# A change to a kernel

A Trainium2 kernel in raw Bass. Each change is traced through the code before it is run; then its result is given, and at the end why.

## The inputs

From the reference program:

~~~python
kernel_name = 'mk_prb_d2_jaxref_r8_60b62a'
~~~

The reference program's inputs, by name, type and shape:

~~~text
L0_attn_hidden_states: float32 [8, 512, 128]
L0_attn_wq: float32 [128, 128]
L0_attn_bq: float32 [128]
L0_attn_wk: float32 [128, 128]
L0_attn_bk: float32 [128]
L0_attn_wv: float32 [128, 128]
L0_attn_bv: float32 [128]
L0_attn_wo: float32 [128, 128]
L0_attn_bo: float32 [128]
L0_ffn_w_router: float32 [128, 8]
L0_ffn_w1: float32 [8, 128, 512]
L0_ffn_b1: float32 [8, 512]
L0_ffn_w2: float32 [8, 512, 128]
L0_ffn_b2: float32 [8, 128]
L1_attn_g1: float32 [128]
L1_attn_Wq: float32 [1024, 128]
L1_attn_Wkv: float32 [128, 128]
L1_attn_Wout: float32 [128, 1024]
L1_attn_g2: float32 [128]
L1_ffn_w_gate: int32 [384, 128]
L1_ffn_w_up: int32 [384, 128]
L1_ffn_w_down: int32 [128, 384]
~~~

## The kernel

This version passes the check below. Parts that the changes do not touch are left out, as marked.

~~~python
from contextlib import ExitStack
import concourse.bass as bass
from concourse import mybir
ALU = mybir.AluOpType
ACT = mybir.ActivationFunctionType
AX = mybir.AxisListType
F32 = mybir.dt.float32
F32R = mybir.dt.float32r
BF16 = mybir.dt.bfloat16
I32 = mybir.dt.int32
U32 = mybir.dt.uint32
P = 128
B = 8
T = 512
E = 128
NT = T // P
# ... lines 17 to 20 left out
HG = 4
G = H0 // HG
# ... lines 23 to 25 left out
BAND = [(0, 384, 0, 128), (0, 512, 0, 0), (0, 512, 1, 0), (128, 384, 1, 0)]
BAND_T = [(0, 384, 0), (0, 512, 384), (0, 512, 896), (128, 384, 1408)]
# ... lines 28 to 30 left out
FC = F0 // P
TT = B * NT
TURN_B = 4
TURNS_B = -(-(TT + NE - 1) // TURN_B)
NS = TURNS_B * TURN_B
# ... lines 36 to 39 left out
H1, D1 = 16, 64
NP = H1 // 2
QB, PB = 3, 4
QSCALE1, NORM_EPS, ROOT_SCALE = 16.0, 1e-12, 4.0
HID = 384
HC = HID // P
DEQUANT = 1.0 / 127.0
DR, AR = 3, 2
PER_N = dict(n_full=11, n_free=11, own=6, var=1, veps=1, rstd=1, xn=1, xcopied=1, halved=8, parted=8,
             k_dma0=16 * HG, k_dma1=16 * HG, k_dma2=16 * HG, k_dma3=16 * HG, lg=1, lge=1, gate=1)
PER_L = dict(d_full=17, d_free=17, own=1, mcol=1)
# ... lines 51 to 61 stand in the diff
N_SORT = 9
class Signal:
    def __init__(self, ctx, nc, phase, name, per):
        self.name = f"{phase}_{name}"
        self.sem = ctx.enter_context(nc.semaphore(self.name))
        self.most = 0
        self.per, self.credit, self.n = per, CREDITED.get(name, 0), 0
    def add(self, k):
        self.n += k
        self.most = max(self.most, self.n)
        return k
    def restart(self):
        self.n = 0
    def at(self, b, k):
        return b * self.per + (k + self.credit)
class Ring:
    def __init__(self, full, free, slots):
        self.full, self.free, self.slots = full, free, slots
        self.number = {}
    def fillable(self, b, what):
        n = self.number.setdefault(what, len(self.number))
        return self.free.at(b, max(n - len(self.slots) + 1, 0))
    def slot(self, what):
        return self.slots[self.number[what] % len(self.slots)]
    def filled(self, b, what):
        return self.full.at(b, self.number[what] + 1)
    def before(self, b, what):
        return self.free.at(b, self.number[what])
    def emptied(self, b, what, before=0):
        return self.free.at(b, max(self.number[what] + 1 - before, 0))
def two_layers(nc, x, wq, bq, wk, bk, wv, bv, wo, bo, w_router, w1, b1, w2, b2,
# ... lines 93 to 95 left out
    with ExitStack() as ctx:
# ... lines 97 to 100 left out
        banks_d = [ctx.enter_context(nc.psum_tensor(f"ring_d{n}", [P, T], F32)) for n in range(DR)]
        gather = ctx.enter_context(nc.psum_tensor("gather", [P, T], F32))
# ... lines 103 to 108 left out
        wq_rep, wk_rep = sb("wq_rep", [P, G, HG, 4, D0]), sb("wk_rep", [P, G, HG, 4, D0])
# ... lines 110 to 118 left out
        ident = sb("ident", [P, P])
# ... lines 120 to 131 left out
        xn, xn_t = sb("xn", [P, NT, E]), sb("xn_t", [P, T])
        stats, mv = sb("stats", [P, NT, 6]), sb("mv", [P, NT, 2])
        veps, rstd = sb("veps", [P, NT]), sb("rstd", [P, NT])
        exponents = sb("exponents", [P, NT + H1])
        full, hi = sb("full", [P, T]), sb("hi", [P, T], F32R)
        k_rows, q_rows = sb("k_rows", [P, G, T], F32R), sb("q_rows", [P, G, T], F32R)
        q_max = sb("q_max", [P, 2, T], F32R)
        rows = sb("rows", [P, H0, T], F32R)
# ... lines 140 to 143 left out
        arena = sb("arena", [P, 16384])
        o_raw, o_t = sb("o_raw", [P, T]), sb("o_t", [P, T])
        rden = sb("rden", [P, NT, HG])
        o_n, acc = sb("o_n", [P, NT, E]), sb("acc", [P, NT, E])
# ... lines 148 to 150 left out
        ksum, klen = sb("ksum", [P, NT]), sb("klen", [P, NT])
        k_stack = k_rows[:, 0:2, :]
        q_sum, q_len, q_rn = sb("q_sum", [P, H1]), sb("q_len", [P, H1]), sb("q_rn", [P, H1])
        probs = arena[:, 0:8 * 2 * HALF0].rearrange("p (h n) -> p h n", h=8)
# ... lines 155 to 162 left out
        x_t = arena[:, b_at + 1536:b_at + 1792].rearrange("p (u t) -> p u t", u=2)
        y_out = arena[:, b_at + 1792:b_at + 2304].rearrange("p (u e) -> p u e", u=TURN_B)
        tile_expert = arena[:, b_at + 2304:b_at + 2304 + NS + 2].bitcast(I32)
        assert b_at + 2304 + NS + 2 <= 16384
        at_place = rows[:, 0:TT * P // T, :].rearrange("p h (a c) -> p (h a) c", c=P)
        spare = rows[:, TT * P // T:, :].rearrange("p h t -> p (h t)")
        parts = spare[:, 0:2 * TT * NS].rearrange("p (t a s) -> p t a s", t=TT, a=2)
        tile_steps, tile_rows = parts[:, :, 0, :], parts[:, :, 1, :]
# ... lines 171 to 183 stand in the diff
        spare = v_aug[:].rearrange("p j h d -> p (j h d)")
        spread_made = spare[:, 0:NP * P].rearrange("p (n d) -> p n d", n=NP)
        v1 = spare[:, 0:NT * D1].rearrange("p (j d) -> p j d", j=NT)
        h1 = spare[:, 256:1792].rearrange("p (c t) -> p c t", c=HC)
        fin = o_t[:].rearrange("p (i e) -> p i e", i=NT)
        rsum = m_cols[:].rearrange("p i h r -> p (i h r)")
        rsum_rows = q_max[:, 0, :]
# ... lines 191 to 196 left out
        ones, before, steps = sort_view(P), sort_view(P), sort_view(TT)
# ... lines 198 to 236 left out
        SB, SR, SC = signals("B", PER_B), signals("R", PER_R), signals("C", PER_C)
        def credit(eng, *names):
            for n in names:
                eng.sem_inc(n.sem, n.credit)
        def phase_end(eng, n):
            eng.drain().then_inc(s_phase, 1)
# ... lines 243 to 248 stand in the diff
        @block.tensor
        def _(pe):
            pe.wait_ge(s_pool, N_POOL)
            def mm(out, lhs, rhs, start=True, stop=True):
                return pe.matmul(out, lhs, rhs, start=start, stop=stop, skip_group_check=True)
            def turn(slot, tile_of, n=NT):
                return [pe.transpose(slot[:, i * P:(i + 1) * P], tile_of(i), ident[:]) for i in range(n)][-1]
            pe.wait_ge(s_set, N_SETUP)
            credit(pe, SA["pv"])
            def turn_x0(b):
                N = SN["N"]
                SN["n_full"].restart()
                pe.wait_ge(SN["xn"].sem, SN["xn"].at(b, 1))
                pe.wait_ge(N.free.sem, N.fillable(b, "xn.T"))
                turn(N.slot("xn.T"), lambda i: xn[:, i, :]).then_inc(N.full.sem, N.full.add(1))
            def project(b, which, g, w):
                N = SN["N"]
# ... lines 266 to 268 left out
            def project_v(b):
                N = SN["N"]
# ... lines 271 to 273 left out
            def route(b):
                N = SN["N"]
# ... lines 276 to 278 left out
            def score_rows(s, t, b, g, i, heads):
                D = s["D"]
                if i == 0 and heads[0] == 0:
                    pe.wait_ge(SN["parted"].sem, SN["parted"].at(b, 2 * g + 2))
                    pe.wait_ge(SN["k_dma"][g].sem, SN["k_dma"][g].at(b, 16 * HG))
                first, many, _, _ = BAND[i]
# ... lines 285 to 291 left out
                pe.wait_ge(D.free.sem, D.fillable(t, ("q_max", g)))
                turn(D.slot(("q_max", g)), lambda i: m_cols[:, i].rearrange("p h r -> p (h r)")).then_inc(D.full.sem, D.full.add(1))
            def attend(b, last):
                s = SA
                D, A = s["D"], s["A"]
                for name in ("d_full", "a_full", "pv"):
                    s[name].restart()
                def score_cols(g, h, half):
                    pe.wait_ge(A.free.sem, A.fillable(b, ("probs", HG * g + h, half)))
                    sl = A.slot(("probs", HG * g + h, half))
                    for j in (2 * half, 2 * half + 1):
                        first, many, at = BAND_T[j]
                        at += 128 if half == 0 else -HALF0
                        ins = mm(sl[:, at:at + many], rows[:, HG * g + h, j * P:(j + 1) * P],
                                 q_max[:, g % 2, first:first + many])
                    ins.then_inc(A.full.sem, A.full.add(1))
                def values(g, js):
                    if js[0] == PV_ORDER[0]:
                        pe.wait_ge(s["masked"].sem, s["masked"].at(b, 2 * HG * (g + 1)))
                        pe.wait_ge(s["g_free"].sem, s["g_free"].at(b, g))
                        pe.wait_ge(SN["n_free"].sem, SN["N"].emptied(b, "v"))
                    for j in js:
                        first, many, at = BAND_T[j]
# ... lines 315 to 319 left out
                        ins.then_inc(s["pv"].sem, s["pv"].add(1))
                def turn_out(g):
                    pe.wait_ge(s["g_free"].sem, s["g_free"].at(b, g + 1))
# ... lines 323 to 328 left out
                        pe.wait_ge(s["q_max"].sem, s["q_max"].at(b, g))
# ... lines 330 to 337 left out
                                pe.wait_ge(s["q_max"].sem, s["q_max"].at(b, g))
# ... lines 339 to 357 left out
                        pe.wait_ge(D.free.sem, D.before(b, ("q_max", 0)))
# ... lines 359 to 405 left out
            def up(b, u):
                pe.wait_ge(s["xt_free"].sem, s["xt_free"].at(b, u + 1))
                pe.wait_ge(s["staged"].sem, s["staged"].at(b, u - 1))
                for c in range(FC):
                    ins = mm(hidden_bank(u, c), staged[:, u, 0:F0].rearrange("p (f c) -> p c f", c=FC)[:, c], x_t[:, u % 2])
                    if (c + 1) % (FC // 2) == 0:
                        ins.then_inc(s["h_full"].sem, s["h_full"].add(1))
            def down(b, u):
                pe.wait_ge(s["h_free"].sem, s["h_free"].at(b, u + 1))
                pe.wait_ge(s["y_free"].sem, s["y_free"].at(b, max(u - 1, 0)))
                for c in range(FC):
                    ins = mm(y_bank(u), hidden[:, u % 2, c],
# ... lines 418 to 442 left out
            def turn_x(b, behind=True):
                s = SR
                R = s["R"]
                if behind:
                    pe.wait_ge(SC["a_free"].sem, SC["A"].emptied(b - 1, ("probs", NP - 1, 2)))
# ... lines 448 to 451 left out
            def project_kv(b):
                R = SR["R"]
                pe.wait_ge(R.free.sem, R.emptied(b, "xa.T"))
                pe.wait_ge(R.free.sem, R.fillable(b, "k|v"))
                sl = R.slot("k|v")
# ... lines 457 to 461 left out
            def first_q(b):
                R = SR["R"]
                for n in range(2):
                    pe.wait_ge(R.free.sem, R.fillable(b, ("q", n)))
                    q_of(n, R.slot(("q", n))).then_inc(R.full.sem, R.full.add(1))
            def turn_k(b):
# ... lines 468 to 477 stand in the diff
                for name in ("d_full", "a_full", "pv"):
                    s[name].restart()
                if not last:
                    SR["r_full"].restart()
                def project_q(n):
                    pe.wait_ge(D.free.sem, D.fillable(b, ("q", n)))
                    q_of(n, D.slot(("q", n))).then_inc(D.full.sem, D.full.add(1))
                def gate_up(c):
                    pe.wait_ge(A.free.sem, A.fillable(b, ("gu", c)))
                    sl = A.slot(("gu", c))
                    [mm(sl[:, n * T:(n + 1) * T], wffn[:, n, c * P:(c + 1) * P], xn_t[:])
# ... lines 489 to 519 stand in the diff
                    pe.wait_ge(D.free.sem, D.fillable(b, ("o", n)))
                    sl = D.slot(("o", n))
                    [mm(sl[D1 * c:D1 * c + D1, j * P:T], v1[:, j, :], p_of(n, c, j), start=(j == 0), stop=(j == NT - 1))
                     for j in range(NT) for c in range(2)][-1].then_inc(D.full.sem, D.full.add(1))
                def sums1(m):
                    if m == 0:
                        pe.wait_ge(s["g_free"].sem, s["g_free"].at(b, 0))
                    for j in range(NT):
                        for h in range(HG):
# ... lines 529 to 544 stand in the diff
                        values1(n - 1)
                        if n % 2 == 0:
                            sums1(n // 2 - 1)
                values1(NP - 1)
                if not last:
                    turn_x(b + 1)
                sums1(NP // 2 - 1)
                pe.wait_ge(s["h1"].sem, s["h1"].at(b, HC))
                pe.wait_ge(D.free.sem, D.fillable(b, "ffn"))
                sl = D.slot("ffn")
# ... lines 555 to 563 left out
                pe.wait_ge(s["g_free"].sem, s["g_free"].at(b, 1))
                pe.wait_ge(s["inverted"].sem, s["inverted"].at(b, 1))
                spread_sums(0)
                spread_sums(1)
                for n in range(NP):
                    if n + 2 < NP:
                        spread_sums(n + 2)
                    pe.wait_ge(D.free.sem, D.emptied(b, ("1/sum", n)))
                    ins = [mm(gather[:, i * P:(i + 1) * P], o1[:, n, i * P:(i + 1) * P], wout1_sb[:, n, :],
                              start=(n == 0 and i == 0), stop=(n == NP - 1)) for i in range(NT)][-1]
                    if n == NP - 1:
# ... lines 575 to 584 stand in the diff
            attend(B - 1, last=True)
        @block.sync
        def _(sp):
            def first(dst, src):
                sp.dma_start(dst, src, allow_slow_non_contiguous=True).then_inc(s_first, 16)
                n_first[0] += 1
            def later(dst, src):
                sp.dma_start(dst, src, allow_slow_non_contiguous=True).then_inc(s_later, 16)
# ... lines 593 to 608 left out
                sp.wait_ge(s["parted"].sem, s["parted"].at(b, 2 * g + 1))
# ... lines 610 to 654 left out
                sp.wait_ge(s["fin"].sem, s["fin"].at(b, 1))
                sp.dma_start(out_d[bass.ds(b, 1)].rearrange("o p i e -> (o p) i e"), fin).then_inc(s["stored"].sem, s["stored"].add(16))
            sp.wait_ge(s["stored"].sem, 16 * B + 1)
        @block.gpsimd
        def _(pool):
# ... lines 660 to 684 left out
                pool.wait_ge(s["var"].sem, s["var"].at(b, k))
                apart(pool)
                pool.tensor_scalar(veps[:], mv[:, :, 1], EPS, None, ALU.add).then_inc(s["veps"].sem, s["veps"].add(1))
                pool.wait_ge(s["veps"].sem, s["veps"].at(b, k))
                pool.tensor_tensor(rstd[:], veps[:], exponents[:, 0:NT], ALU.pow).then_inc(s["rstd"].sem, s["rstd"].add(1))
# ... lines 690 to 696 left out
                pool.wait_ge(s["xn"].sem, s["xn"].at(b, 1))
                pool.tensor_copy(xn_all[:, bass.ds(b * NT, NT), :], xn[:]).then_inc(s["xcopied"].sem, s["xcopied"].add(1))
# ... lines 699 to 703 left out
                        pool.wait_ge(s["A"].free.sem, s["A"].emptied(b, ("probs", h, half)))
# ... lines 705 to 710 left out
                            pattern=[[0, 2], [-1 if half == 0 else 1, P]], channel_multiplier=1 if half == 0 else -1).then_inc(s["masked"].sem, s["masked"].add(1))
# ... lines 712 to 764 left out
                pool.tensor_copy(tokens_now[:], turn).then_inc(SB["turn"].sem, SB["turn"].add(1))
# ... lines 766 to 771 left out
            pool.wait_ge(SB["turn"].sem, SB["turn"].at(0, 1))
# ... lines 773 to 781 left out
                    pool.wait_ge(SB["turn"].sem, SB["turn"].at(b, 1))
# ... lines 783 to 794 left out
                pool.wait_ge(s["added"].sem, s["added"].at(b, 0))
# ... lines 796 to 805 left out
                pool.wait_ge(s["sums"].sem, s["sums"].at(b, k))
                pool.tensor_tensor(q_len[:, 0:2 * NT], q_sum[:, 0:2 * NT], exponents[:, NT:3 * NT],
                                   ALU.pow).then_inc(s["lens"].sem, s["lens"].add(1))
            def k_length(b):
                s = SR
                pool.wait_ge(s["sums"].sem, s["sums"].at(b, 1))
                pool.tensor_tensor(klen[:], ksum[:], exponents[:, NT:2 * NT], ALU.pow).then_inc(s["lens"].sem, s["lens"].add(1))
            def attend(b, last):
                s = SC
                for name in ("veps", "rstd", "lens", "masked"):
                    s[name].restart()
                for name in () if last else ("veps", "rstd", "lens"):
                    SR[name].restart()
                for n in range(NP):
# ... lines 820 to 826 stand in the diff
                            v = arena[:, at + lo:at + lo + 2 * gap].rearrange("p (j t) -> p j t", j=2)[:, :, 0:P]
                            ins = pool.affine_select(out=v, in_=v, compare_op=ALU.is_ge, fill=0.0, base=0,
                                                     pattern=[[0, 2], [1, P]], channel_multiplier=-1)
                        ins.then_inc(s["masked"].sem, s["masked"].add(1))
# ... lines 831 to 852 left out
        def _(act):
# ... lines 854 to 862 left out
            def x_turned0(b):
                N = SN["N"]
# ... lines 865 to 867 left out
            def halve(b, which, g, col, scale):
                s = SN
                N = s["N"]
                act.wait_ge(N.full.sem, N.filled(b, (which, g)))
                act.wait_ge(s["parted"].sem, s["parted"].at(b, 2 * g + (which == "q")))
                sl = N.slot((which, g))
# ... lines 874 to 882 left out
            def attend(b, last):
                s = SA
                A = s["A"]
# ... lines 886 to 888 left out
                    act.wait_ge(s["pv"].sem, s["pv"].at(b, g + 1))
                    if g:
                        act.wait_ge(s["D"].full.sem, s["D"].filled(b, ("o.T", g - 1)))
                    act.activation(o_raw[:], gather[:], ACT.Copy).then_inc(s["g_free"].sem, s["g_free"].add(1))
                for g in range(G):
                    ahead = g + 2 < G or not last
                    b_ahead = b + (g + 2) // G
                    for i in range(HG):
                        h = HG * g + i
                        for half in range(2):
                            act.wait_ge(A.full.sem, A.filled(b, ("probs", h, half)))
                            sl = A.slot(("probs", h, half))
                            if half == 0:
                                act.wait_ge(s["pv"].sem, s["pv"].at(b, max(g - 1, 0)))
# ... lines 903 to 930 left out
            with act.Fori(0, TURNS_B) as b:
                for u in range(TURN_B):
                    act.wait_ge(s["y_full"].sem, s["y_full"].at(b, max(u - 2 + 1, 0)))
                    for c in range(FC):
                        if c % (FC // 2) == 0:
                            act.wait_ge(s["h_full"].sem, s["h_full"].at(b, 2 * u + c // (FC // 2) + 1))
                        ins = act.activation(hidden[:, u % 2, c], hidden_bank(u, c), ACT.Relu,
# ... lines 938 to 941 left out
            def move_x(b):
                s = SR
                s["moved"].restart()
                act.wait_ge(s["r_full"].sem, s["R"].filled(b, "xn.T"))
                act.activation(xn_t[:], s["R"].slot("xn.T"), ACT.Copy).then_inc(s["moved"].sem, s["moved"].add(1))
            def move_kv(b):
                s = SR
                act.wait_ge(s["r_full"].sem, s["R"].filled(b, "k|v"))
                kv = tiles(s["R"].slot("k|v"))
                act.activation(v1, kv[:, :, D1:2 * D1], ACT.Copy)
                act.activation(kf, kv[:, :, 0:D1], ACT.Copy)
# ... lines 953 to 961 stand in the diff
                for n in range(2):
                    act.wait_ge(s["r_full"].sem, s["R"].filled(b, ("q", n)))
                    if n:
                        act.wait_ge(s["sums"].sem, s["sums"].at(b, 2))
                    act.activation(q_sq.rearrange("p g d -> p (g d)"), s["R"].slot(("q", n)),
                                   ACT.Square).then_inc(s["squared"].sem, s["squared"].add(1))
            def attend(b, last):
                s = SC
                D, A = s["D"], s["A"]
                s["a_free"].restart()
                s["squared"].restart()
                def squares(n):
                    act.wait_ge(D.full.sem, D.filled(b, ("q", n)))
                    if n == 2:
                        act.wait_ge(SR["sums"].sem, SR["sums"].at(b, 3))
                    else:
                        act.wait_ge(s["sums"].sem, s["sums"].at(b, n - 2))
                    act.activation(q_sq.rearrange("p g d -> p (g d)"), D.slot(("q", n))[:],
                                   ACT.Square).then_inc(s["squared"].sem, s["squared"].add(1))
                def gate_up(c):
                    act.wait_ge(A.full.sem, A.filled(b, ("gu", c)))
                    sl = A.slot(("gu", c))
                    act.wait_ge(s["h1"].sem, s["h1"].at(b, max(c - 1, 0)))
                    act.activation(gu[:, c % 2, 0, :], sl[:, 0:T], ACT.Tanh, scale=0.5)
# ... lines 986 to 1008 stand in the diff
                    move_x(b + 1)
# ... lines 1010 to 1019 stand in the diff
        @block.vector
        def _(dve):
            def setup(ins):
                ins.then_inc(s_set, 1)
# ... lines 1024 to 1028 left out
            def row_stats(s, src, b):
                for i in range(NT):
                    ins = dve.bn_stats(stats[:, i, :], src(i))
                ins.then_inc(s["own"].sem, s["own"].add(1))
                dve.wait_ge(s["own"].sem, s["own"].at(b, s["own"].n))
                apart(dve)
                for i in range(NT):
                    ins = dve.bn_aggr(mv[:, i, :], stats[:, i, :])
                ins.then_inc(s["var"].sem, s["var"].add(1))
            def row_apply(s, k, src, dst, b):
                dve.wait_ge(s["rstd"].sem, s["rstd"].at(b, k))
                dve.wait_ge(s["var"].sem, s["var"].at(b, k))
                for i in range(NT):
                    ins = dve.tensor_scalar(dst[:, i, :], src(i), mv[:, i, 0:1], rstd[:, i:i + 1], ALU.subtract, ALU.mult)
# ... lines 1043 to 1054 left out
                dve.wait_ge(s["xcopied"].sem, s["xcopied"].at(b, 0))
                row_apply(s, 1, lambda i: x_of(b)[:, i, :], xn, b).then_inc(s["xn"].sem, s["xn"].add(1))
# ... lines 1057 to 1060 left out
                                         in1=full[:], op0=ALU.mult, op1=ALU.add).then_inc(s["parted"].sem, s["parted"].add(1))
            def v_out(b):
                N = SN["N"]
# ... lines 1064 to 1067 left out
            def gate(b):
                s = SN
                N = s["N"]
                dve.wait_ge(N.full.sem, N.filled(b, "logits"))
                lv = N.slot("logits")[:, 0:NT * NE].rearrange("p (i e) -> p i e", i=NT)
                dve.reduce_max(lmx[:], lv, AX.X).then_inc(s["own"].sem, s["own"].add(1))
                dve.wait_ge(s["own"].sem, s["own"].at(b, s["own"].n))
                ins = dve.tensor_tensor(lg[:], lv, lmx[:].unsqueeze(2).to_broadcast([P, NT, NE]), ALU.subtract)
                ins.then_inc(N.free.sem, 1)
                dve.wait_ge(N.free.sem, N.emptied(b, "logits"))
                dve.scalar_tensor_tensor(out=lg2[:], in0=lg[:], scalar=0.0, in1=rev_e[:], op0=ALU.is_ge, op1=ALU.mult).then_inc(s["own"].sem, s["own"].add(1))
                dve.wait_ge(s["own"].sem, s["own"].at(b, s["own"].n))
                dve.reduce_max(cmx[:], lg2[:], AX.X).then_inc(s["lg"].sem, s["lg"].add(1))
                dve.wait_ge(s["lg"].sem, s["lg"].at(b, 1))
                dve.tensor_tensor(hot[:], lg2[:], cmx[:].unsqueeze(2).to_broadcast([P, NT, NE]), ALU.is_equal).then_inc(s["own"].sem, s["own"].add(1))
                dve.wait_ge(s["own"].sem, s["own"].at(b, s["own"].n))
                dve.wait_ge(s["lge"].sem, s["lge"].at(b, 1))
                dve.reduce_sum(lsum[:], lge[:], AX.X).then_inc(s["own"].sem, s["own"].add(1))
                dve.wait_ge(s["own"].sem, s["own"].at(b, s["own"].n))
# ... lines 1087 to 1115 left out
            def attend(b, last):
                s = SA
                D, A = s["D"], s["A"]
# ... lines 1119 to 1315 left out
            x_copied(0, 0)
            x_copied(0, 1)
            with dve.Fori(0, TURNS_B - 1) as b:
# ... lines 1319 to 1325 stand in the diff
                dve.wait_ge(s["own"].sem, s["own"].at(b, s["own"].n))
                dve.reciprocal(dst, length).then_inc(s["own"].sem, s["own"].add(1))
                dve.wait_ge(s["own"].sem, s["own"].at(b, s["own"].n))
            def add_experts(b):
                s = SR
                dve.wait_ge(s["back"].sem, s["back"].at(b, 16 * NT))
                dve.tensor_tensor(y_back, y_back, wgt_all[:, bass.ds(b * NT, NT)].unsqueeze(2).to_broadcast([P, NT, E]),
# ... lines 1333 to 1336 left out
            def x_turned(b):
                R = SR["R"]
# ... lines 1339 to 1341 left out
                dve.tensor_scalar(xa_t[:], R.slot("xa.T"), g1_col[:, 0:1], None, ALU.mult).then_inc(R.free.sem, R.free.add(1))
            def kv_out(b):
                s = SR
                R = s["R"]
                dve.wait_ge(s["moved"].sem, s["moved"].at(b, 2))
                dve.sem_inc(R.free.sem, R.free.add(1))
                dve.reduce_sum(ksum[:], kn, AX.X).then_inc(s["sums"].sem, s["sums"].add(1))
# ... lines 1349 to 1390 stand in the diff
                    if c:
                        dve.wait_ge(s["h1"].sem, s["h1"].at(b, c))
                    dve.scalar_tensor_tensor(out=full[:], in0=gu[:, c % 2, 0, :], scalar=1.0, in1=gu[:, c % 2, 1, :], op0=ALU.add,
                                             op1=ALU.mult).then_inc(s["own"].sem, s["own"].add(1))
                    dve.wait_ge(s["own"].sem, s["own"].at(b, s["own"].n))
                    dve.scalar_tensor_tensor(out=h1[:, c, :], in0=full[:], scalar=0.5, in1=gu[:, c % 2, 2, :],
                                             op0=ALU.mult, op1=ALU.mult).then_inc(s["h1"].sem, s["h1"].add(1))
                def values_out(n):
                    dve.wait_ge(D.full.sem, D.filled(b, ("o", n)))
                    dve.tensor_copy(o1[:, n, :], D.slot(("o", n))[:]).then_inc(D.free.sem, D.free.add(1))
# ... lines 1401 to 1406 stand in the diff
                    if n:
                        values_out(n - 1)
                    if not last and n == 3:
# ... lines 1410 to 1441 left out
                        k_unit(b + 1)
                if not last:
                    q_unit(SR, 1, b + 1)
# ... lines 1445 to 1450 stand in the diff
                dve.wait_ge(s["own"].sem, s["own"].at(b, s["own"].n))
                dve.wait_ge(s["stored"].sem, s["stored"].at(b, 0))
                dve.tensor_tensor(fin, y1, acc[:], ALU.add).then_inc(s["fin"].sem, s["fin"].add(1))
                dve.wait_ge(s["fin"].sem, s["fin"].at(b, 1))
            add_experts(0)
            row_stats(SR, lambda i: x_of(0)[:, i, :], 0)
            row_apply(SR, 1, lambda i: x_of(0)[:, i, :], xn, 0).then_inc(SR["xn"].sem, SR["xn"].add(1))
            dve.wait_ge(SR["xn"].sem, SR["xn"].at(0, 1))
            row_stats(SR, lambda i: xn[:, i, :], 0)
            row_apply(SR, 2, lambda i: xn[:, i, :], xa, 0).then_inc(SR["xa"].sem, SR["xa"].add(1))
            x_turned(0)
            kv_out(0)
            q_sums(SR, 1, 0)
            q_unit(SR, 0, 0)
            q_sums(SR, 2, 0)
# ... lines 1466 to 1471 stand in the diff
        counts = {v.name: (v.most, v.per) for s in (SN, SL, SA, SB, SR, SC) for v in s.values() if isinstance(v, Signal)}
        assert all(n == per for n, per in counts.values()), {k: v for k, v in counts.items() if v[0] != v[1]}
        assert (n_pool[0], n_set[0], n_first[0], n_later[0]) == (N_POOL, N_SETUP_ALL, N_FIRST, N_LATER), \
# ... lines 1475 to 1503 left out
~~~

## The check

Each version is built for the chip and then run in the instruction-level simulator with its race detector on. The run must end, and the outputs must be finite and agree with the reference within bounds. A version can fail by a data race, a semaphore race, a deadlock, NaN or inf, wrong values, a read of memory that it has not written, or a refusal by the build. The simulator fills memory that was never written with NaN and refuses most reads of bytes that still belong to an earlier tile.

## Change 1, to the kernel above

~~~diff
--- before.py
+++ after.py
@@ -51,11 +51,11 @@
 PER_A = dict(d_full=74, d_free=74, a_full=32, a_free=32, own=9, mcol=G, q_max=G, masked=32, pv=G, g_free=G)
 PER_B = dict(xt_full=4, xt_free=4, staged=4, h_full=4 * 2, h_free=4, y_full=4, y_free=4,
              turn=1, in0=16, in1=16, in2=16, in3=16, out0=16, out1=16, out2=16, out3=16)
-PER_R = dict(r_full=7, r_free=7, own=13, var=2, veps=2, rstd=2, xn=1, xa=1, squared=2, sums=3, lens=3, q_n=2, k_n=1, moved=4,
+PER_R = dict(r_full=7, r_free=7, own=9, var=2, veps=2, rstd=2, xn=1, xa=1, squared=2, sums=3, lens=3, k_n=1, moved=4,
              picked=1, back=16 * NT, added=1)
-PER_C = dict(squared=6, d_full=24, d_free=23, a_full=35, a_free=35, own=24, var=1, veps=1, rstd=1,
-             sums=6, lens=6, q_n=6, h1=3, masked=24, pv=4, g_free=2, inverted=1, fin=1, stored=16)
-CREDITED = dict(d_free=1, a_free=1, g_free=1, sums=1, h1=1, r_free=1, added=1, n_free=1, parted=1, q_max=1, xcopied=1, stored=1, pv=1,
+PER_C = dict(squared=6, d_full=24, d_free=23, a_full=34, a_free=34, own=18, var=1, veps=1, rstd=1,
+             sums=6, lens=6, q_lo=8, h1=3, masked=24, pv=4, g_free=2, inverted=1, fin=1, stored=16)
+CREDITED = dict(q_lo=1, d_free=1, a_free=1, g_free=1, sums=1, h1=1, r_free=1, added=1, n_free=1, parted=1, q_max=1, xcopied=1, stored=1, pv=1,
                 xt_free=1, y_full=1, y_free=1, staged=2, out0=1, out1=1, out2=1, out3=1)
 N_POOL, N_SETUP, N_SETUP_ALL, N_FIRST, N_LATER = 23, 17, 19, 29, 10
 N_LATE = 38
@@ -171,13 +171,13 @@
         probs1 = arena[:, 0:10240].rearrange("p (n t) -> p n t", n=PB)
         o1 = arena[:, 10240:14336].rearrange("p (n t) -> p n t", n=NP)
         q_sq = arena[:, 14336:14848].rearrange("p (g d) -> p g d", d=D1)
-        q_n = arena[:, 14848:15360].rearrange("p (g d) -> p g d", d=D1)
+        q_full = arena[:, 14848:15360]
+        q_nat = [t.rearrange("p (g d) -> p g d", d=D1) for t in
+                 (wk_rep[:].rearrange("p g h c d -> p (g h c d)"), o_n[:].rearrange("p i e -> p (i e)"))]
+        k_nat = wq_rep[:].rearrange("p g h c d -> p (g h c d)").rearrange("p (i r d) -> p i r d", i=NT, r=2)
+        q_hi, q_lo = rows[:, 0:QB, :], rows[:, QB:2 * QB, :]
         kf, kn = (arena[:, at:at + 256].rearrange("p (i d) -> p i d", i=NT) for at in (15360, 15616))
         y_back = arena[:, 15872:16384].rearrange("p (i e) -> p i e", i=NT)
-        spare = rows[:, 2 * QB:2 * QB + 4, :].rearrange("p h t -> p (h t)")
-        q_nat = spare.rearrange("p (n g a d) -> p n g a d", n=2, a=2, d=D1)
-        spare = rows[:, 2 * QB + 4:2 * QB + 6, :].rearrange("p h t -> p (h t)")
-        k_nat = spare.rearrange("p (a i r d) -> p a i r d", a=2, i=NT, r=2)
         spare = xn_all[:].rearrange("p t e -> p (t e)")
         gu = spare[:, 0:3072].rearrange("p (n a t) -> p n a t", n=2, a=3)
         y1, xa = (spare[:, at:at + 512].rearrange("p (i e) -> p i e", i=NT) for at in (3072, 3584))
@@ -243,6 +243,8 @@
             eng.wait_ge(s_phase, 5 * n)
         def apart(eng):
             eng.sem_inc(s_apart[0 if eng is nc.vector else 1], 1)
+        def of_half(c):
+            return slice(D1 * c, D1 * c + D1)
         def tiles(slot):
             return slot[:, :].rearrange("p (i e) -> p i e", i=NT)
         block = ctx.enter_context(nc.Block())
@@ -468,10 +470,15 @@
                 s = SR
                 R = s["R"]
                 pe.wait_ge(s["k_n"].sem, s["k_n"].at(b, 1))
-                for a in range(2):
-                    pe.wait_ge(R.free.sem, R.fillable(b, ("k.T", a)))
-                    turn(R.slot(("k.T", a)),
-                         lambda i: k_nat[:, a, i].rearrange("p r d -> p (r d)").bitcast(F32)).then_inc(R.full.sem, R.full.add(1))
+                pe.wait_ge(R.free.sem, R.fillable(b, "k.T"))
+                turn(R.slot("k.T"), lambda i: k_nat[:, i].rearrange("p r d -> p (r d)")).then_inc(R.full.sem, R.full.add(1))
+            def two_heads(n, i):
+                return q_nat[n % 2][:, 2 * i:2 * i + 2, :].rearrange("p g d -> p (g d)")
+            def turn_first_q(b):
+                R = SR["R"]
+                pe.wait_ge(R.free.sem, R.emptied(b, ("q", 0)))
+                pe.wait_ge(R.free.sem, R.fillable(b, "q.T"))
+                turn(R.slot("q.T"), lambda i: two_heads(0, i)).then_inc(R.full.sem, R.full.add(1))
             def attend(b, last):
                 s = SC
                 D, A = s["D"], s["A"]
@@ -489,31 +496,31 @@
                      for n in range(2)][-1].then_inc(A.full.sem, A.full.add(1))
                 def turn_q(n):
                     if n < 2:
-                        pe.wait_ge(SR["q_n"].sem, SR["q_n"].at(b, n + 1))
+                        pe.wait_ge(SR["r_free"].sem, SR["R"].emptied(b, ("q", n)))
                     else:
-                        pe.wait_ge(s["q_n"].sem, s["q_n"].at(b, n - 1))
+                        pe.wait_ge(D.free.sem, D.emptied(b, ("q", n)))
                     pe.wait_ge(A.free.sem, A.fillable(b, ("q.T", n)))
-                    sl = A.slot(("q.T", n))
-                    [pe.transpose(sl[:, c * T + i * P:c * T + (i + 1) * P],
-                                  q_nat[:, n % 2, 2 * i + c].rearrange("p a d -> p (a d)").bitcast(F32), ident[:])
-                     for c in range(2) for i in range(NT)][-1].then_inc(A.full.sem, A.full.add(1))
-                def stacked(out, j, q):
-                    mm(out, k_stack[:, 0, j * P:(j + 1) * P], q, stop=False)
-                    return mm(out, k_stack[:, 1, j * P:(j + 1) * P], q, start=False)
+                    turn(A.slot(("q.T", n)), lambda i: two_heads(n, i)).then_inc(A.full.sem, A.full.add(1))
+                def side_by_side(outs, j, n, first):
+                    for last, (k_part, q_part) in enumerate(((0, q_hi), (0, q_lo), (1, q_hi))):
+                        ins = [mm(outs[c], k_stack[of_half(c), k_part, j * P:(j + 1) * P], q_part[of_half(c), n % QB, first:T],
+                                  start=(last == 0), stop=(last == 2)) for c in range(2)]
+                    return ins
                 def scores(n):
-                    at = 2 * (n % QB)
-                    pe.wait_ge(A.free.sem, A.emptied(b, ("q.T", n)))
+                    pe.wait_ge(s["q_lo"].sem, s["q_lo"].at(b, n + 1))
                     for c in range(2):
                         pe.wait_ge(A.free.sem, A.fillable(b, ("probs", n, c)))
-                        sl = A.slot(("probs", n, c))
-                        stacked(sl[:, 0:512], 0, rows[:, at + c, :])
-                        stacked(sl[:, 512:896], 1, rows[:, at + c, 128:512]).then_inc(A.full.sem, A.full.add(1))
+                    sl = [A.slot(("probs", n, c)) for c in range(2)]
+                    side_by_side([sl[c][:, 0:512] for c in range(2)], 0, n, 0)
+                    for ins in side_by_side([sl[c][:, 512:896] for c in range(2)], 1, n, 128):
+                        ins.then_inc(A.full.sem, A.full.add(1))
+                def late_scores(n):
                     pe.wait_ge(A.free.sem, A.fillable(b, ("probs", n, 2)))
                     sl = A.slot(("probs", n, 2))
-                    stacked(sl[:, 0:512], 2, rows[:, at:at + 2, 256:512])
-                    stacked(sl[:, 512:768], 3, rows[:, at:at + 2, 384:512]).then_inc(A.full.sem, A.full.add(1))
+                    side_by_side([sl[:, c * T:c * T + 256] for c in range(2)], 2, n, 256)
+                    side_by_side([sl[:, c * T + 256:c * T + 384] for c in range(2)], 3, n, 384)[-1].then_inc(A.full.sem, A.full.add(1))
                 def p_of(n, c, j):
-                    at = ((c * 896, 512), (c * 896 + 512, 384), (1792 + c * 256, 256), (2304 + c * 128, 128))[j]
+                    at = ((c * 896, 512), (c * 896 + 512, 384), (1792 + c * 384, 256), (2048 + c * 384, 128))[j]
                     return probs1[:, n % PB, at[0]:at[0] + at[1]]
                 def values1(n):
                     pe.wait_ge(s["masked"].sem, s["masked"].at(b, 3 * (n + 1)))
@@ -529,16 +536,17 @@
                             ins = mm(gather[32 * h:32 * h + 32, j * P:T], pick_sum[:, m, :], p_of(2 * m + h // 2, h % 2, j),
                                      start=(m == 0 and j == 0), stop=(m == NP // 2 - 1 and j == NT - 1))
                     ins.then_inc(s["pv"].sem, s["pv"].add(1))
-                pe.wait_ge(SR["moved"].sem, SR["moved"].at(b, 4))
-                pe.wait_ge(SR["r_free"].sem, SR["R"].emptied(b, ("k.T", 1)))
-                turn_q(0)
+                pe.wait_ge(SR["moved"].sem, SR["moved"].at(b, 3))
+                pe.wait_ge(SR["r_free"].sem, SR["R"].emptied(b, "k.T"))
                 gate_up(0)
+                pe.wait_ge(SR["r_free"].sem, SR["R"].emptied(b, "q.T"))
                 for n in range(NP):
+                    scores(n)
                     if n + 2 < NP:
                         project_q(n + 2)
+                    late_scores(n)
                     if n + 1 < NP:
                         turn_q(n + 1)
-                    scores(n)
                     if n < 2:
                         gate_up(n + 1)
                     if n:
@@ -575,10 +583,12 @@
                         ins.then_inc(D.full.sem, D.full.add(1))
                     if n == NP - 2 and not last:
                         turn_k(b + 1)
+                        turn_first_q(b + 1)
             turn_x(0, behind=False)
             project_kv(0)
             first_q(0)
             turn_k(0)
+            turn_first_q(0)
             pe.wait_ge(s_late, N_LATE)
             with pe.Fori(0, B - 1) as b:
                 attend(b, last=False)
@@ -820,7 +830,7 @@
                     if n + 2 < NP:
                         q_length(s, n + 1, b)
                     at = (n % PB) * 2560
-                    for third, spans in enumerate((((0, 512),), ((896, 512),), ((1792, 256), (2304, 128)))):
+                    for third, spans in enumerate((((0, 512),), ((896, 512),), ((1792, 256), (2176, 256)))):
                         pool.wait_ge(s["A"].free.sem, s["A"].emptied(b, ("probs", n, third)))
                         apart(pool)
                         for lo, gap in spans:
@@ -953,9 +963,14 @@
                 act.activation(kn, kv[:, :, 0:D1], ACT.Square).then_inc(s["moved"].sem, s["moved"].add(1))
             def move_k(b):
                 s = SR
-                for a in range(2):
-                    act.wait_ge(s["r_full"].sem, s["R"].filled(b, ("k.T", a)))
-                    act.activation(k_stack[:, a, :], s["R"].slot(("k.T", a)), ACT.Copy).then_inc(s["moved"].sem, s["moved"].add(1))
+                act.wait_ge(s["r_full"].sem, s["R"].filled(b, "k.T"))
+                act.activation(k_stack[:, 0, :], s["R"].slot("k.T"), ACT.Copy).then_inc(s["moved"].sem, s["moved"].add(1))
+            def move_first_q(b):
+                s = SR
+                act.wait_ge(s["r_full"].sem, s["R"].filled(b, "q.T"))
+                act.wait_ge(SC["q_lo"].sem, SC["q_lo"].at(b, 0))
+                act.activation(q_full, s["R"].slot("q.T"), ACT.Copy)
+                act.activation(q_hi[:, 0, :], s["R"].slot("q.T"), ACT.Copy).then_inc(s["moved"].sem, s["moved"].add(1))
             def first_squares(b):
                 s = SR
                 s["squared"].restart()
@@ -986,23 +1001,31 @@
                     act.activation(gu[:, c % 2, 1:3, :], sl[:].rearrange("p (a t) -> p a t", a=2),
                                    ACT.Copy).then_inc(A.free.sem, A.free.add(1))
                 def q_turned(n):
-                    at = 2 * (n % QB)
                     act.wait_ge(A.full.sem, A.filled(b, ("q.T", n)))
-                    act.activation(rows[:, at:at + 2, :], A.slot(("q.T", n))[:].rearrange("p (h t) -> p h t", h=2),
-                                   ACT.Copy).then_inc(A.free.sem, A.free.add(1))
-                q_turned(0)
+                    act.wait_ge(s["q_lo"].sem, s["q_lo"].at(b, n))
+                    sl = A.slot(("q.T", n))[:, 0:T]
+                    act.activation(q_full, sl, ACT.Copy)
+                    act.activation(q_hi[:, n % QB, :], sl, ACT.Copy).then_inc(A.free.sem, A.free.add(1))
+                def exp_of(n, third):
+                    act.wait_ge(A.full.sem, A.filled(b, ("probs", n, third)))
+                    sl = A.slot(("probs", n, third))
+                    if third == 0:
+                        act.wait_ge(s["pv"].sem, s["pv"].at(b, max(n // 2 - 1, 0)))
+                    if third < 2:
+                        dst, src = probs1[:, n % PB, third * 896:third * 896 + 896], sl[:, 0:896]
+                    else:
+                        dst = probs1[:, n % PB, 1792:2560].rearrange("p (c t) -> p c t", c=2)
+                        src = sl[:].rearrange("p (c t) -> p c t", c=2)[:, :, 0:384]
+                    act.activation(dst, src, ACT.Exp).then_inc(A.free.sem, A.free.add(1))
                 gate_up(0)
                 for n in range(NP):
+                    exp_of(n, 0)
+                    exp_of(n, 1)
                     if n + 2 < NP:
                         squares(n + 2)
+                    exp_of(n, 2)
                     if n + 1 < NP:
                         q_turned(n + 1)
-                    for third, (lo, hi_, width) in enumerate(((0, 896, 896), (896, 1792, 896), (1792, 2560, 768))):
-                        act.wait_ge(A.full.sem, A.filled(b, ("probs", n, third)))
-                        sl = A.slot(("probs", n, third))
-                        if third == 0:
-                            act.wait_ge(s["pv"].sem, s["pv"].at(b, max(n // 2 - 1, 0)))
-                        act.activation(probs1[:, n % PB, lo:hi_], sl[:, 0:width], ACT.Exp).then_inc(A.free.sem, A.free.add(1))
                     if n < 2:
                         gate_up(n + 1)
                 if not last:
@@ -1010,10 +1033,12 @@
                     move_kv(b + 1)
                     first_squares(b + 1)
                     move_k(b + 1)
+                    move_first_q(b + 1)
             move_x(0)
             move_kv(0)
             first_squares(0)
             move_k(0)
+            move_first_q(0)
             with act.Fori(0, B - 1) as b:
                 attend(b, last=False)
             attend(B - 1, last=True)
@@ -1319,7 +1344,7 @@
                 run_experts(b, last=False)
             run_experts(TURNS_B - 1, last=True)
             phase_end(dve, 2)
-            credit(dve, SC["d_free"], SC["g_free"], SC["sums"], SC["h1"], SR["added"], SR["r_free"], SR["sums"])
+            credit(dve, SC["d_free"], SC["g_free"], SC["sums"], SC["h1"], SC["q_lo"], SR["added"], SR["r_free"], SR["sums"])
             def inverse(s, length, dst, k, b, scale):
                 dve.wait_ge(s["lens"].sem, s["lens"].at(b, k))
                 dve.tensor_scalar(length, length, scale, NORM_EPS, ALU.mult, ALU.max).then_inc(s["own"].sem, s["own"].add(1))
@@ -1349,42 +1374,45 @@
             def k_unit(b):
                 s = SR
                 inverse(s, klen[:], ksum[:], 1, b, 1.0)
-                dve.scalar_tensor_tensor(out=kn, in0=kf, scalar=ROOT_SCALE, in1=ksum[:].unsqueeze(2).to_broadcast([P, NT, D1]),
-                                         op0=ALU.mult, op1=ALU.mult).then_inc(s["own"].sem, s["own"].add(1))
-                dve.wait_ge(s["own"].sem, s["own"].at(b, s["own"].n))
-                twice = kn.unsqueeze(2).to_broadcast([P, NT, 2, D1])
-                dve.tensor_copy(k_nat[:, 0], twice).then_inc(s["own"].sem, s["own"].add(1))
-                dve.wait_ge(s["own"].sem, s["own"].at(b, s["own"].n))
-                dve.tensor_tensor(k_nat[:, 1], twice, k_nat[:, 0].bitcast(F32), ALU.subtract).then_inc(s["k_n"].sem, s["k_n"].add(1))
+                for r in range(2):
+                    ins = dve.scalar_tensor_tensor(out=k_nat[:, :, r, :], in0=kf, scalar=ROOT_SCALE,
+                                                   in1=ksum[:].unsqueeze(2).to_broadcast([P, NT, D1]), op0=ALU.mult, op1=ALU.mult)
+                ins.then_inc(s["k_n"].sem, s["k_n"].add(1))
             def q_sums(s, k, b):
                 dve.wait_ge(s["squared"].sem, s["squared"].at(b, k))
                 dve.reduce_sum(q_sum[:, 0:2 * NT], q_sq, AX.X).then_inc(s["sums"].sem, s["sums"].add(1))
             def q_unit(s, n, b):
                 ring, k = (s["R"], n) if s is SR else (s["D"], n - 2)
                 inverse(s, q_len[:, 0:2 * NT], q_rn[:, 0:2 * NT], k + 2 if s is SR else k + 1, b, QSCALE1)
-                if k:
-                    dve.wait_ge(s["q_n"].sem, s["q_n"].at(b, k))
+                if n == 2:
+                    dve.wait_ge(SR["r_full"].sem, SR["R"].filled(b, "q.T"))
+                elif n > 2:
+                    dve.wait_ge(SC["a_full"].sem, SC["A"].filled(b, ("q.T", n - 2)))
                 dve.scalar_tensor_tensor(
-                    out=q_n, in0=ring.slot(("q", n))[:, :].rearrange("p (g d) -> p g d", d=D1), scalar=QSCALE1 * ROOT_SCALE,
+                    out=q_nat[n % 2], in0=ring.slot(("q", n))[:, :].rearrange("p (g d) -> p g d", d=D1), scalar=QSCALE1 * ROOT_SCALE,
                     in1=q_rn[:, 0:2 * NT].unsqueeze(2).to_broadcast([P, 2 * NT, D1]), op0=ALU.mult,
                     op1=ALU.mult).then_inc(ring.free.sem, ring.free.add(1))
-                dve.wait_ge(ring.free.sem, ring.emptied(b, ("q", n)))
-                if n > 1:
-                    dve.wait_ge(SC["a_full"].sem, SC["A"].filled(b, ("q.T", n - 2)))
-                dve.tensor_copy(q_nat[:, n % 2, :, 0, :], q_n).then_inc(s["own"].sem, s["own"].add(1))
-                dve.wait_ge(s["own"].sem, s["own"].at(b, s["own"].n))
-                dve.tensor_tensor(q_nat[:, n % 2, :, 1, :], q_n, q_nat[:, n % 2, :, 0, :].bitcast(F32),
-                                  ALU.subtract).then_inc(s["q_n"].sem, s["q_n"].add(1))
+            def q_low(n):
+                s = SC
+                dve.tensor_tensor(q_lo[:, n % QB, :], q_full, q_hi[:, n % QB, :].bitcast(F32),
+                                  ALU.subtract).then_inc(s["q_lo"].sem, s["q_lo"].add(1))
             def k_turned(b):
                 R = SR["R"]
+                dve.wait_ge(SR["moved"].sem, SR["moved"].at(b, 3))
+                dve.tensor_tensor(k_stack[:, 1, :], R.slot("k.T"), k_stack[:, 0, :].bitcast(F32),
+                                  ALU.subtract).then_inc(R.free.sem, R.free.add(1))
+            def first_q_turned(b):
+                R = SR["R"]
                 dve.wait_ge(SR["moved"].sem, SR["moved"].at(b, 4))
-                dve.sem_inc(R.free.sem, R.free.add(2))
+                dve.wait_ge(R.free.sem, R.emptied(b, "k.T"))
+                dve.sem_inc(R.free.sem, R.free.add(1))
+                q_low(0)
             def attend(b, last):
                 s = SC
                 D, A = s["D"], s["A"]
-                for name in ("d_free", "own", "var", "sums", "q_n", "h1", "g_free", "inverted", "fin"):
+                for name in ("d_free", "own", "var", "sums", "q_lo", "h1", "g_free", "inverted", "fin"):
                     s[name].restart()
-                for name in () if last else ("r_free", "own", "var", "xn", "xa", "sums", "q_n", "k_n", "added"):
+                for name in () if last else ("r_free", "own", "var", "xn", "xa", "sums", "k_n", "added"):
                     SR[name].restart()
                 def silu_up(c):
                     dve.wait_ge(A.free.sem, A.emptied(b, ("gu", c)))
@@ -1401,6 +1429,10 @@
                 for n in range(NP):
                     if n + 2 < NP:
                         q_sums(s, n + 1, b)
+                    if n + 1 < NP:
+                        dve.wait_ge(A.free.sem, A.emptied(b, ("q.T", n + 1)))
+                        q_low(n + 1)
+                    if n + 2 < NP:
                         q_unit(s, n + 2, b)
                     if n < 3:
                         silu_up(n)
@@ -1445,6 +1477,8 @@
                     k_turned(b + 1)
                 dve.wait_ge(D.full.sem, D.full.at(b, s["d_full"].per))
                 row_stats(s, lambda i: gather[:, i * P:(i + 1) * P], b)
+                if not last:
+                    first_q_turned(b + 1)
                 row_apply(s, 1, lambda i: gather[:, i * P:(i + 1) * P], y1, b).then_inc(s["g_free"].sem, s["g_free"].add(1))
                 dve.wait_ge(s["g_free"].sem, s["g_free"].at(b, 2))
                 dve.tensor_tensor(y1, y1, g2_all[:].unsqueeze(1).to_broadcast([P, NT, E]), ALU.mult).then_inc(s["own"].sem, s["own"].add(1))
@@ -1466,6 +1500,7 @@
             k_unit(0)
             q_unit(SR, 1, 0)
             k_turned(0)
+            first_q_turned(0)
             with dve.Fori(0, B - 1) as b:
                 attend(b, last=False)
             attend(B - 1, last=True)
~~~

### Trace

1. Hunks in order.
 - Constants: PER_R own 13→9, q_n dropped. PER_C a_full/a_free 35→34, own 24→18, q_n→q_lo=8. CREDITED gains q_lo.
 - Views: q_n becomes q_full; q_nat moves to wk_rep and o_n, k_nat to wq_rep; q_hi and q_lo are rows 0..2 and 3..5.
 - `of_half`: partition slices.
 - PE: one k.T and a new q.T in ring R; scores become 64-row matmul pairs; `late_scores`; p_of offsets; attend order.
 - Pool: mask spans of third 2.
 - ACT: move_k, move_first_q, q_turned, exp_of, new order.
 - DVE: q_lo credit, k_unit, q_unit, q_low, k_turned, first_q_turned.

2. Counts.
 - R is filled by xn.T, xa.T, k|v, q0, q1, k.T, q.T: 7.
 - A takes 3 gu, 24 probs and q.T for n=1..7: 34.
 - SR own loses two in k_unit and one in each of two q_unit calls: 13-4=9. SC own loses six: 18.
 - moved is 1 (xn_t), 2 (kv), 3 (k), 4 (q).
 - q_lo: attend restarts it, adds 7 (n=1..7), then `first_q_turned(b + 1)` adds the eighth. The per-loop maximum of 8 matches PER_C.

3. Does q_lo's numbering meet its waits? The credit makes it 1; q_low(0) makes it 2. `s["q_lo"].at(b, n + 1)` for b=0, n=0 is 2. For n=7 it is 9, the credit plus eight. move_first_q(1) waits at(1,0)=9, so q_low(7) has finished reading q_full before ACT overwrites it. q_turned(n) waits at(b,n), meaning q_low(n-1) is done. All increments come from DVE. These values fit.

4. View shapes. a_full=32 in phase A is 2·H0, so H0=16, G=4 and, with E=128, D0=8; wq_rep has 4·4·4·8=512 elements. That gives k_nat 4×2×64 and q_nat 8×64. `two_heads(n, i)` takes groups 2i and 2i+1, 128 contiguous columns; after the transpose partition 64c+d holds head c. k_nat's r dimension puts the same key in both halves, so `of_half(c)` pairs correctly. The sum k_hi·q_hi + k_hi·q_lo + k_lo·q_hi omits only low·low. Phase-C users of o_n, wq_rep or wk_rep in left-out lines cannot be seen; printed uses stop with layer 0, before phase_end.

5. Two row tiles in one PSUM bank? The Trainium skill's PSUM page says TensorE writes from different row tiles to one bank may collide. In `scores`, c=0 and c=1 use consecutive A numbers, hence different slots. In late_scores, `sl[:, c * T:c * T + 256]` puts c=0 in the first 2 KiB and c=1 in the second; j=3 adds 256..383 in the same bank as its own c. No bank gets both row tiles within one filling. The start of j=3 clears bits of a bank whose j=2 group is already complete, so no partial sum is lost. In j=0, 0:512 is one bank; j=1 starts at 512 in the next.

6. Completion counting. `for ins in side_by_side(...)` iterates the returned pair and increments twice, once per head; late_scores increments on the final matmul. The TensorE page says matmuls end in program order, so this covers all earlier ones. The loop name `last` in side_by_side is local to that function.

7. Ring A order. PE: gu0=0, p00=1, p01=2, p02=3, q.T1=4, gu1=5, p10=6, p11=7, p12=8, q.T2=9, gu2=10, p20=11. ACT frees gu0, exp(0,0), exp(0,1), exp(0,2), q_turned(1), gate_up(1): the same order. p02 needs two frees, gu0 and exp(0,0), both available.

8. Deadlock, first trip. PE scores(0) needs q_lo 2, then projects q2; ACT squares(2) follows exp(0,1). PE late_scores(0) and turn_q(1) need only q1 emptied and A space. ACT exp(0,2), q_turned(1); DVE q_low(1), q_unit(2). Middle trip n=3: turn_q(4) needs q4 emptied, done by DVE at trip 2 after q_low(3). exp_of(4,0) waits pv 1, given by sums1(0) at PE trip 2. Last trip n=7: no projection, no q.T; values1(7) follows. D numbers q2,q3,o0,q4,o1 match DVE's freeing order. At the loop's end PE turn_first_q waits q0 emptied and space in R, DVE waits moved 4 only afterwards, and ACT's q_lo wait was met earlier. No cycle shows.

9. Reuse of q_hi/q_lo slots, three deep. q_turned(n) follows exp_of(n-1,2), so late_scores(n-1) and all reads of n-3 are done. q_low(n+1) waits for that q_turned. At the wrap, move_first_q(b+1) writes slot 0 after exp_of(7,2), past the reads of n=6.

10. q_nat reuse. Slot 0 for n=2 waits R's q.T filled; n>2 waits q.T(n-2) filled. The next batch's q_unit(SR,1) follows q_low(7), which waited for q.T7 to be emptied. q_unit(SR,0,b+1) needs a projection made after all probs were emptied, so q.T6 was read. k_nat: k_turned waited moved 3, so its transposes ended.

11. Removed DVE waits. q_unit no longer waits on its own output. No DVE instruction now reads q_nat; PE does, behind ring.free. q_rn is rewritten only after the next inverse waits on `own`, an in-order DVE increment. q_low reads q_full/q_hi after `A.emptied(("q.T", n + 1))`; that increment is on ACT's second copy, and ACT is strict FIFO, so q_full is written too. In first_q_turned the bare `sem_inc` stands behind the wait on k.T emptied and moved 4.

12. Operands. k_turned has one PSUM input, `R.slot("k.T")`, and one SBUF input; q_low has two SBUF inputs from partition 0. F32R outputs are written by compute instructions, so rounded as before. Matmul halves start at partitions 0 or 64 on both operands.

13. Mask and p_of. Third 2 stores c at 1792+384c, j=3 at 2048+384c. Spans (1792,256) give 1792 and 2048; (2176,256) give 2176 and 2432. The slice end 2688 exceeds 2560, but `[:, :, 0:P]` stops at 2560; at n%4=3 the slice end is 10368, inside the arena tensor.

14. R beside A. gate_up(0) is issued after k.T is emptied but before q.T is. Is q.T's bank in A slot 0? R's slot list is left out. turn_x waits on A's last probs, which suggests R lies in A's four banks; four slots in order put number 6 at index 2, in A slot 1, and q1 (index 0) is freed before k.T. The scores wait for q.T emptied. No printed line contradicts this.

15. Weighing. Counts, orders and layouts agree. The riskiest new access is gate_up(0) beside the live q.T bank, which rests on unseen slots; the riskiest printed one, q_full rewritten by ACT, is closed by `act.wait_ge(s["q_lo"].sem, s["q_lo"].at(b, n))`. The forecast is a pass.

Verdict before the run: it passes the check (chance of passing: 80 in 100).

### Result

The version passed the check. It also gave the right result on a Trainium2 chip.

## Why change 1 passed

A near version failed with a semaphore race:

~~~text
SemaphoreRace: DVE (I-6237) increments semaphore 168:R_r_free from 7 to 8 and is not ordered after PE (I-6884)'s wait for it >= 7, which can be met by DVE (I-6233) (incremented it to 6), DVE (I-6235) (incremented it to 7) and also by DVE (I-6233) (incremented it to 6) and this update: on hardware the wait may pass after either.
~~~

From that version to this one:

~~~diff
--- before.py
+++ after.py
@@ -1405,4 +1405,5 @@
                 R = SR["R"]
                 dve.wait_ge(SR["moved"].sem, SR["moved"].at(b, 4))
+                dve.wait_ge(R.free.sem, R.emptied(b, "k.T"))
                 dve.sem_inc(R.free.sem, R.free.add(1))
                 q_low(0)
~~~

The easiest place to break is the bare `dve.sem_inc(R.free.sem, R.free.add(1))` in `first_q_turned`. It follows `k_turned`'s subtract, which reads `R.slot("k.T")`, writes `k_stack[:, 1, :]` and also counts on `R.free`.

Ring R is numbered xn.T, xa.T, k|v, q0, q1, k.T, q.T. With the credit of 1, emptying q1, k.T and q.T gives 6, 7 and 8 for `b` = 0, the calls before the loop. The PE wait for 7 is likely `SR["R"].emptied(b, "k.T")`, placed before `gate_up(0)`.

`moved` at 4 shows that q.T was copied. It does not show that the Vector subtract ended. The Trainium skill's PSUM page says a sequencer instruction waits only for earlier ones to be dispatched. So in the near version the bare increment could raise 6 to 7 in place of the subtract, and PE could pass too soon. The message says this: 7 can be met by I-6235 or by "this update", I-6237.

The added `dve.wait_ge(R.free.sem, R.emptied(b, "k.T"))` holds the increment until 7 is reached, so only the subtract can supply 7 and only the bare increment 8. The rule, from the message: one wait must not be satisfiable by different unordered increments. At stake is likely `gate_up(0)` writing a bank that still holds k.T; the slot lists are left out. No chip run of the near version is shown.

The trace in hindsight. Step 11 decided it: "the bare `sem_inc` stands behind the wait on k.T emptied and moved 4". It named the right line but not the danger, that without it 7 could come from either increment. Step 15 ranked other accesses as riskiest: `gate_up(0)` beside q.T, and `q_full`.

The recounts hold: R 7, A 34, own 9 and 18, `q_lo` 8, and the slice end 10368.

Step 14 guessed R's slot list. Step 4 left open the unseen users of `wq_rep`, `wk_rep` and `o_n`. The passing check shows no fault from either in the simulator's runs, and the chip run gave a right result; neither shows the slot list itself.

To carry over. When a bare Vector `sem_inc` follows a compute instruction counting on the same semaphore, check that it first waits for that instruction's own count or is otherwise ordered after that instruction's increment. A wait on another engine's progress orders the two increments only where that progress itself had to wait for the first, as in `kv_out`, where `moved` at 2 depends on `project_kv`'s wait for xa.T emptied.
